# Shared-expert unit 5 moved into the overflow-turn loop, with new PSUM bank assignments and unit semaphore counts

A Trainium2 kernel in raw Bass, reviewed for correctness before it was run.

## The reference

~~~python
import numpy as np
import jax
import jax.numpy as jnp
def _softmax(x, axis=-1):
    return jax.nn.softmax(x, axis=axis)
def _gelu(x):
    return jax.nn.gelu(x, approximate=True)
def _silu(x):
    return jax.nn.silu(x)
def _sigmoid(x):
    return jax.nn.sigmoid(x)
def _layernorm(x, axis=-1, eps=1e-05):
    m = jnp.mean(x, axis=axis, keepdims=True)
    v = jnp.var(x, axis=axis, keepdims=True)
    return (x - m) / jnp.sqrt(v + eps)
def _scatter_add(tgt, idx, src, axis=0):
    return tgt.at[idx].add(src)
def _segment_sum(src, seg, n):
    return jax.ops.segment_sum(src, seg, n)
kernel_name = 'mk_xattn_ffn_d1_seqx_r8_1d90e1'
def setup_inputs(seed: int=0):
    np.random.seed(seed)
    _w = jnp.asarray
    def _rec_inputs():
        import jax
        import jax.numpy as jnp
        _rk = jax.random.key(seed)
        x = 0.5 + 0.2887 * jax.random.normal(jax.random.fold_in(_rk, 1), (4, 256, 256), jnp.float32)
        _lenS = 256 - jax.random.randint(jax.random.fold_in(_rk, 7), (4,), 0, max(1, 256 // 4) + 1, jnp.int32)
        _lenS2 = 256 - jax.random.randint(jax.random.fold_in(_rk, 8), (4,), 0, max(1, 256 // 4) + 1, jnp.int32)
        _ctx_512P = jax.random.normal(jax.random.fold_in(_rk, 11), (4, 16, 64), jnp.float32)
        _ctx_512c = jax.random.dirichlet(jax.random.fold_in(_rk, 511), 0.3 * jnp.ones((16,), jnp.float32), (4, 256))
        _ctx_512t = jnp.einsum('bsk,bkd->bsd', _ctx_512c, _ctx_512P)
        _ctx_512t = _ctx_512t * jax.lax.rsqrt(jnp.mean(jnp.square(_ctx_512t)) + 1e-12) * 0.953939
        ctx_512 = 7.22013e-05 + 1.00017 * (_ctx_512t + 0.3 * jax.random.normal(jax.random.fold_in(_rk, 611), (4, 256, 64), jnp.float32))
        _validS = jnp.arange(256)[None, :] < _lenS[:, None]
        _validS2 = jnp.arange(256)[None, :] < _lenS2[:, None]
        _causal = jnp.tril(jnp.ones((256, 256), dtype=bool))
        mask_SxS2_bk1 = jnp.broadcast_to(_validS2[0:1, :], (256, 256))
        mask_BxS2_bf0 = jnp.logical_not(jnp.ones((4, 256), dtype=bool))
        return (x, ctx_512, mask_SxS2_bk1, mask_BxS2_bf0)
    x, ctx_512, mask_SxS2_bk1, mask_BxS2_bf0 = _rec_inputs()
    def _L0_xattn_setup():
        import jax, jax.numpy as jnp
        import numpy as np
        B, S, H = (8, 256, 64)
        key = jax.random.key(seed)
        kq, kk, kqc, kwq, kwk = jax.random.split(key, 5)
        q = jax.random.normal(kq, (B, S, H), dtype=jnp.float32)
        k = jax.random.normal(kk, (B, S, H), dtype=jnp.float32)
        qc_score = jax.random.uniform(kqc, (B, S, S), dtype=jnp.float32)
        attn_mask = jnp.triu(jnp.ones((S, S), dtype=bool), k=1)
        key_padding_mask = jnp.zeros((B, S), dtype=bool)
        scale = 1.0 / np.sqrt(H)
        Wq = jax.random.normal(kwq, (H, H), dtype=jnp.float32) * scale
        Wk = jax.random.normal(kwk, (H, H), dtype=jnp.float32) * scale
        bq = jnp.zeros((H,), dtype=jnp.float32)
        bk = jnp.zeros((H,), dtype=jnp.float32)
        return {'q': q, 'k': k, 'attn_mask': attn_mask, 'key_padding_mask': key_padding_mask, 'qc_score': qc_score, 'Wq': Wq, 'bq': bq, 'Wk': Wk, 'bk': bk}
    _L0_xattn_all = _L0_xattn_setup()
    _L0_xattn_in = {k: v for k, v in _L0_xattn_all.items() if k in ('Wq', 'bq', 'Wk', 'bk')}
    del _L0_xattn_all
    def _L0_ffn_setup():
        import jax, jax.numpy as jnp
        import numpy as np
        B, T, D, E, F, K, ND = (2, 32, 256, 64, 64, 4, 4)
        H = F * K
        N_SHARED = 2
        key = jax.random.key(seed)
        ks = jax.random.split(key, 12)
        s = lambda k, shape: jax.random.normal(k, shape, jnp.float32) * 0.02
        x = jax.random.normal(ks[0], (B, T, D), jnp.float32)
        Wr = s(ks[1], (E, D))
        router_bias = jnp.zeros((E,), jnp.float32)
        affinity = s(ks[2], (E, ND))
        te_W1 = s(ks[3], (D // 2, D))
        te_b1 = jnp.zeros((D // 2,), jnp.float32)
        te_W2 = s(ks[4], (ND, D // 2))
        te_b2 = jnp.zeros((ND,), jnp.float32)
        Wg = s(ks[5], (E, D, F))
        Wu = s(ks[6], (E, D, F))
        Wd = s(ks[7], (E, F, D))
        Sg = s(ks[8], (N_SHARED, D, H))
        Su = s(ks[9], (N_SHARED, D, H))
        Sd = s(ks[10], (N_SHARED, H, D))
        return dict(x=x, Wr=Wr, router_bias=router_bias, affinity=affinity, te_W1=te_W1, te_b1=te_b1, te_W2=te_W2, te_b2=te_b2, Wg=Wg, Wu=Wu, Wd=Wd, Sg=Sg, Su=Su, Sd=Sd)
    _L0_ffn_all = _L0_ffn_setup()
    _L0_ffn_in = {k: v for k, v in _L0_ffn_all.items() if k in ('Wr', 'router_bias', 'affinity', 'te_W1', 'te_b1', 'te_W2', 'te_b2', 'Wg', 'Wu', 'Wd', 'Sg', 'Su', 'Sd')}
    del _L0_ffn_all
    return {'x': x, 'ctx_512': ctx_512, 'mask_SxS2_bk1': mask_SxS2_bk1, 'mask_BxS2_bf0': mask_BxS2_bf0, 'L0_xattn_Wq': _L0_xattn_in['Wq'], 'L0_xattn_bq': _L0_xattn_in['bq'], 'L0_xattn_Wk': _L0_xattn_in['Wk'], 'L0_xattn_bk': _L0_xattn_in['bk'], 'L0_ffn_Wr': _L0_ffn_in['Wr'], 'L0_ffn_router_bias': _L0_ffn_in['router_bias'], 'L0_ffn_affinity': _L0_ffn_in['affinity'], 'L0_ffn_te_W1': _L0_ffn_in['te_W1'], 'L0_ffn_te_b1': _L0_ffn_in['te_b1'], 'L0_ffn_te_W2': _L0_ffn_in['te_W2'], 'L0_ffn_te_b2': _L0_ffn_in['te_b2'], 'L0_ffn_Wg': _L0_ffn_in['Wg'], 'L0_ffn_Wu': _L0_ffn_in['Wu'], 'L0_ffn_Wd': _L0_ffn_in['Wd'], 'L0_ffn_Sg': _L0_ffn_in['Sg'], 'L0_ffn_Su': _L0_ffn_in['Su'], 'L0_ffn_Sd': _L0_ffn_in['Sd']}
def reference(x, ctx_512, mask_SxS2_bk1, mask_BxS2_bf0, L0_xattn_Wq, L0_xattn_bq, L0_xattn_Wk, L0_xattn_bk, L0_ffn_Wr, L0_ffn_router_bias, L0_ffn_affinity, L0_ffn_te_W1, L0_ffn_te_b1, L0_ffn_te_W2, L0_ffn_te_b2, L0_ffn_Wg, L0_ffn_Wu, L0_ffn_Wd, L0_ffn_Sg, L0_ffn_Su, L0_ffn_Sd):
    import jax
    import jax.numpy as jnp
    def _L0_xattn_ref(q, k, attn_mask, key_padding_mask, qc_score, Wq, bq, Wk, bk):
        import jax, jax.numpy as jnp
        import numpy as np
        B, S, H = (8, 256, 64)
        qp = jnp.einsum('bsh,oh->bso', q, Wq) + bq
        kp = jnp.einsum('bth,oh->bto', k, Wk) + bk
        scaling = jnp.asarray(float(H) ** (-0.5), dtype=qp.dtype)
        scores = jnp.einsum('bsh,bth->bst', qp, kp) * scaling
        scores = scores * qc_score
        mask = attn_mask[None, :, :] | key_padding_mask[:, None, :]
        scores = jnp.where(mask, -jnp.inf, scores)
        return jax.nn.softmax(scores, axis=-1)
    def _L0_ffn_ref(x, Wr, router_bias, affinity, te_W1, te_b1, te_W2, te_b2, Wg, Wu, Wd, Sg, Su, Sd):
        import jax, jax.numpy as jnp
        import numpy as np
        B, T, D, E, F, K, ND = (2, 32, 256, 64, 64, 4, 4)
        H = F * K
        N_SHARED = 2
        b, t, d = x.shape
        n = b * t
        flat = x.reshape(n, d)
        xm = x.mean(axis=1)
        h1 = jax.nn.gelu(xm @ te_W1.T + te_b1, approximate=False)
        task_dist = jax.nn.softmax(h1 @ te_W2.T + te_b2, axis=-1)
        dom = task_dist @ affinity.T
        logits = (flat @ Wr.T).reshape(b, t, E) + 0.5 * dom[:, None, :]
        logits = logits.reshape(n, E)
        scores = jax.nn.softmax(logits, axis=-1)
        _, topk_idx = jax.lax.top_k(logits + router_bias, K)
        topk_scores = jnp.take_along_axis(scores, topk_idx, axis=-1)
        topk_scores = topk_scores / (topk_scores.sum(-1, keepdims=True) + 1e-08)
        combine = jnp.zeros((n, E), x.dtype).at[jnp.arange(n)[:, None], topk_idx].add(topk_scores)
        g = jnp.einsum('nd,edf->enf', flat, Wg)
        u = jnp.einsum('nd,edf->enf', flat, Wu)
        h = jax.nn.silu(g) * u
        hw = h * combine.T[:, :, None]
        out = jnp.einsum('enf,efd->nd', hw, Wd)
        for i in range(Sg.shape[0]):
            sh = jax.nn.silu(flat @ Sg[i]) * (flat @ Su[i])
            out = out + sh @ Sd[i]
        return out.reshape(b, t, d)
    x = x + _L0_xattn_ref(ctx_512, ctx_512, mask_SxS2_bk1, mask_BxS2_bf0, _layernorm(x, axis=-1), L0_xattn_Wq, L0_xattn_bq, L0_xattn_Wk, L0_xattn_bk)
    x = x + _L0_ffn_ref(_layernorm(x, axis=-1), L0_ffn_Wr, L0_ffn_router_bias, L0_ffn_affinity, L0_ffn_te_W1, L0_ffn_te_b1, L0_ffn_te_W2, L0_ffn_te_b2, L0_ffn_Wg, L0_ffn_Wu, L0_ffn_Wd, L0_ffn_Sg, L0_ffn_Su, L0_ffn_Sd)
    return x
_drawn_inputs = setup_inputs
def setup_inputs(seed=0):
    import zlib
    import numpy as np
    out = dict(_drawn_inputs(seed))
    spreads = {'L0_xattn_bq': (0.0, 0.8),
     'L0_xattn_bk': (0.0, 0.8),
     'L0_ffn_router_bias': (0.0, 0.8),
     'L0_ffn_te_b1': (0.0, 2.0),
     'L0_ffn_te_b2': (0.0, 2.0)}
    factors = {'L0_ffn_Wr': 7.691,
     'L0_ffn_affinity': 8.0,
     'L0_ffn_te_W1': 182.265,
     'L0_ffn_te_W2': 8.0,
     'L0_ffn_Wg': 7.189,
     'L0_ffn_Wu': 7.097,
     'L0_ffn_Wd': 7.109,
     'L0_ffn_Sg': 6.796,
     'L0_ffn_Su': 6.7,
     'L0_ffn_Sd': 6.72}
    for name, (base, spread) in spreads.items():
        noise = np.random.default_rng([zlib.crc32(name.encode()), seed]).standard_normal(out[name].shape)
        drawn = base * np.exp(spread * noise) if base else spread * noise
        out[name] = jnp.asarray(drawn.astype(out[name].dtype))
    for name, factor in factors.items():
        out[name] = (out[name] * factor).astype(out[name].dtype)
    return out
~~~

## The kernel before

This version passed the check below.

Parts that the change does not touch are left out, as marked.

~~~python
from contextlib import ExitStack
import concourse.bass as bass
from concourse import mybir
F32 = mybir.dt.float32
F16 = mybir.dt.float16
BF16 = mybir.dt.bfloat16
I32 = mybir.dt.int32
U32 = mybir.dt.uint32
U8 = mybir.dt.uint8
ALU = mybir.AluOpType
ACT = mybir.ActivationFunctionType
AX = mybir.AxisListType
P = 128
B, S, D = 4, 256, 256
H = 64
E, F, K, ND = 64, 64, 4, 4
NSH, HSH = 2, 256
N = B * S
NT = N // P
TPB = S // P
DC = D // P
HB = P // 2
NP = E // 2
OT = 16
MAXOV = 32
NG = 2 * MAXOV
ND2 = (NP + OT) // 2
SLOTS = (NP + MAXOV) * P
STEP = N
NJ = NT * K
GJ = 2 * K
BIG = 1e30
SENTINEL = -3e38
CHOSEN = 3e38
ROUND = 12582912.0
SKIP = 5001.0
EPS = 1e-5
XD = 3
XB = 2 * XD
YD = 3
GROUP_W = DC * 2 * F + D // 2
G0, G1 = 0, DC * 2 * F
MASK_BANK = (2, 3, 0, 1)
LG_BANK = (4, 6)
NC = 12
SORT_AT = 5
EARLY_SETS = 4
ADD_ORDER = ([(i, k) for k in range(3) for i in range(3)] + [(0, 3), (3, 0), (4, 0)] + [(3, 1), (4, 1), (5, 0)]
             + [(5, 1), (6, 0), (7, 0)] + [(1, 3), (2, 3), (3, 2), (3, 3), (4, 2), (4, 3), (5, 2), (5, 3),
                                           (6, 1), (6, 2), (6, 3), (7, 1), (7, 2), (7, 3)])
SET_START = (0, 9, 12, 15, 18)
UNIT_AFTER = (8, 13, 16, 20)
UNIT_AT = 11
SHARED_AFTER = (25, 27, 28, 30)
def last_add(i):
    return max(n for n, (tile, _) in enumerate(ADD_ORDER) if tile == i)
EARLY = 3
DRAIN_UNIT = EARLY + 1
UNIT_BANKS = ((0, 1), (2, 3), (4, 6), (6, 7), (6, 7), (2, 3), (0, 1), (2, 3))
NR = NJ // GJ
def build_xattn_moe(nc, x, proj, amask, kmask, router, task, b2, rbias, shared, w, out):
    z_dram = nc.dram_tensor("z_rows", (N, D), F32, kind="Internal").ap()
    y_dram = nc.dram_tensor("y_slots", (SLOTS, D), I32, kind="Internal").ap()
    with ExitStack() as ctx:
        def sb(name, shape, dt=F32):
            return ctx.enter_context(nc.sbuf_tensor(name, shape, dt))
        def sem(name):
            return ctx.enter_context(nc.semaphore(name))
        w_sb = sb("w_sb", [P, E, GROUP_W])
        wgu_v = w_sb[:, :, G0:G1].rearrange("p e (c n) -> p e c n", c=DC)
        shared_sb = sb("shared_sb", [P, NSH * 2 * DC * HSH + NSH * DC * D])
        sgu_sb = shared_sb[:, 0:NSH * 2 * DC * HSH].rearrange("p (i g c h) -> p i g c h", i=NSH, g=2, c=DC)
        sd_sb = shared_sb[:, NSH * 2 * DC * HSH:].rearrange("p (q d) -> p q d", d=D)
        proj_sb = sb("proj_sb", [P, N + 2 * H + 2])
        router_sb = sb("router_sb", [P, DC * E + DC * P + ND + 1])
        wr_sb = router_sb[:, 0:DC * E].rearrange("p (c e) -> p c e", c=DC)
        te1_sb = router_sb[:, DC * E:DC * (E + P)].rearrange("p (c j) -> p c j", c=DC)
        te2_sb = router_sb[:, DC * (E + P):DC * (E + P) + ND]
        b1_sb = router_sb[:, DC * (E + P) + ND:]
        aff_sb = sb("aff_sb", [ND, E])
        b2_sb = sb("b2_sb", [B, ND])
        rb_sb = sb("rb_sb", [P, E])
        amask_sb = sb("amask_sb", [P, TPB, S], U8)
        kmask_sb = sb("kmask_sb", [B, S], U8)
        xs = sb("xs", [P, NT, D])
        z = sb("z", [P, NT, D])
        zT = sb("zT", [P, DC, N])
        hsh = sb("hsh", [P, NSH * DC, N])
        qc = hsh[:, 0:2, :].rearrange("p a n -> p (a n)").rearrange("p (i d) -> p i d", d=D)
        qkT = sb("qkT", [P, 2, N])
        sgu_v = qkT[:, :, :].rearrange("p a (r n) -> p a r n", r=2)
        sc = sb("sc", [P, 2, TPB, S])
        amask_bf = z[:, 4, :].bitcast(BF16)
        kmask_bf = z[0:B, 6, 0:S // 2].bitcast(BF16)
        xg = sb("xg", [P, XB, D])
        xgT = sb("xgT", [P, 2, 2, DC, P])
        sg = sb("sg", [P, 2, 2, F])
        hh = sb("hh", [P, 2, 2, 2, F])
        hT = sb("hT", [P, 2, 2, P])
        ysb = sb("ysb", [P, YD, 2, D])
        tok_now = sb("tok_now", [P, 2], U32)
        ident = sb("ident", [P, P])
        ident_bf = sb("ident_bf", [P, P], BF16)
        ones_bf = sb("ones_bf", [P, P], BF16)
        tri = sb("tri", [P, P], BF16)
        tri_less = sb("tri_less", [E, E], BF16)
        lanes = sb("lanes", [P, P, GJ], F16)
        pair_lanes = sb("pair_lanes", [P, P, GJ], F16)
        e_step = sb("e_step", [1, E], BF16)
        tok_no = sb("tok_no", [P, NT])
        st = sb("st", [P, NT, 6])
        mv1 = sb("mv1", [P, NT, 2])
        mv2 = sb("mv2", [P, NT, 2])
        rstd1 = sb("rstd1", [P, NT])
        rstd2 = sb("rstd2", [P, NT])
        nmr1 = sb("nmr1", [P, NT])
        nmr2 = sb("nmr2", [P, NT])
        veps = sb("veps", [P, 2, NT])
        mhalf = sb("mhalf", [P, NT])
        smin = sb("smin", [P, NT])
        ssum = sb("ssum", [P, NT])
        skeep = sb("skeep", [P, NT])
        rinv = sb("rinv", [P, NT])
        zsum = sb("zsum", [P, DC, B])
        h1 = sb("h1", [P, B])
        warm = sb("warm", [1, 2])
        tl = sb("tl", [B, 4, ND])
        ts_ = sb("ts_", [B, 4])
        tdT = sb("tdT", [ND, B])
        lb = proj_sb[:, 0:NT * (E + 4)].rearrange("p (i e) -> p i e", i=NT)
# ... lines 131 to 174 left out
        banks = ctx.enter_context(nc.psum_tensor("pb", [P, 8, 512], F32))
# ... lines 176 to 201 left out
        logit_sb, lmax_ok, lsub_ok, lexp_ok = sem("logit_sb"), sem("lmax_ok"), sem("lsub_ok"), sem("lexp_ok")
        unit_ps, unit_sb, unit_h = sem("unit_ps"), sem("unit_sb"), sem("unit_h")
        got = [sem(f"got{n}") for n in range(XB)]
        xT_ps, xT_sb, tok_set, gu_ps, silu_ok, h_ok, hT_ps, hT_sb, y_ps, y_sb = (
# ... lines 206 to 220 left out
        def y_buffer(n):
            b = n % NC
            return z[:, b, :] if b < NT else xg[:, 2 + b - NT, :]
        units = [(0, 0, 0), (0, 0, 1), (0, 1, 0), (1, 0, 0), (1, 1, 0), (0, 1, 1), (1, 0, 1), (1, 1, 1)]
        block = ctx.enter_context(nc.Block())
        @block.sync
        def _(sp):
# ... lines 228 to 254 left out
            for d in range(ND2):
                sp.wait_ge(y_sb, d + 1)
                store(slice(2 * d * P, 2 * (d + 1) * P), d % YD).then_inc(y_out[d % YD], 16)
                if d == 0:
                    sp.wait_ge(at_ok, 2)
                if d < OT + 2 and d % 2 == 0:
                    pair = experts_of(slice(2 * d, 2 * d + 4))
                if d < OT + 2:
# ... lines 263 to 384 left out
        def _(act):
# ... lines 386 to 431 left out
            for half in range(2):
                act.wait_ge(lb_ok, 2 + half)
                a.activation(logit[:, 4 * half:4 * half + 4, :],
                             pb[LG_BANK[half]][:, 0:4 * E].rearrange("p (i e) -> p i e", e=E), ACT.Identity).then_inc(logit_sb, 1)
            act.wait_ge(lsub_ok, 1)
            a.activation(logit[:, :, :], logit[:, :, :], ACT.Exp).then_inc(lexp_ok, 1)
            def unit(n):
                act.wait_ge(unit_ps, n + 1)
                if n >= 2:
                    act.wait_ge(unit_h, n - 1)
                gate_bank, up_bank = UNIT_BANKS[n]
                a.activation(sgu_v[:, 0, n % 2, :], pb[gate_bank][:, :], ACT.Silu).then_inc(unit_sb, 1)
                if n < EARLY:
                    a.activation(sgu_v[:, 1, n % 2, :], pb[up_bank][:, :], ACT.Identity).then_inc(unit_sb, 1)
            def value(r, of_tile, with_no, base):
                act.wait_ge(onehot, 2 * (base + r) + 1)
                for c in range(GJ // K):
                    i = r * GJ // K + c
                    a.activation(with_no[:, :, c * K:(c + 1) * K], of_tile[:, :, c * K:(c + 1) * K], ACT.Identity,
                                 scale=tok_no[:, i:i + 1]).then_inc(valued, 1)
            for r in range(NR):
                value(r, first_oh[:, 0, r, :, :], first_oh[:, 1, r, :, :], 0)
            for n in range(EARLY):
                unit(n)
            def gate(d, n):
                act.wait_ge(gu_ps, d + 1)
                a.activation(sg[:, n, :, :], pb[2 + n][:, 0:4 * F].rearrange("p (i f) -> p i f", i=2)[:, :, 0:F], ACT.Silu).then_inc(silu_ok, 1)
            def evac_hT(d, n):
                act.wait_ge(hT_ps, d + 1)
                a.activation(hT[:, n, :, :], pb[2 + n][:, 256:512].rearrange("p (i n) -> p i n", i=2), ACT.Identity).then_inc(hT_sb, 1)
            def evac_y(d, ring):
                act.wait_ge(y_ps, d + 1)
                for i in range(2):
                    ins = a.activation(ysb[:, ring, i, :].rearrange("p (h c) -> p h c", h=2), banks[:, 4:6, i * P:(i + 1) * P], ACT.Identity)
                ins.then_inc(y_sb, 1)
            def free_y(d):
                if d >= YD:
                    act.wait_ge(y_out[d % YD], 16 * (d // YD))
            n_turns = turn_count(act)
            for d in range(ND2):
                if d >= 2:
                    act.wait_ge(h_ok, d - 1)
                gate(d, d % 2)
                if d >= 1:
                    if d >= 3:
                        act.wait_ge(y_ps, d - 2)
                    evac_hT(d - 1, (d - 1) % 2)
                if d >= 2:
                    free_y(d - 2)
                    evac_y(d - 2, (d - 2) % YD)
                if d < NR:
                    if d >= 2:
                        act.wait_ge(listed, NR + d - 1)
                    value(d, oh_tile[:, d % 2, :, :], oh_val[:, d % 2, :, :], NR)
                if d == UNIT_AT + 7:
                    unit(EARLY)
            act.wait_ge(y_ps, ND2 - 2)
            evac_hT(ND2 - 1, (ND2 - 1) % 2)
            for d in range(ND2 - 2, ND2):
                free_y(d)
                evac_y(d, d % YD)
            with act.Fori(0, n_turns) as turn:
                d, n, ring = turn + ND2, ND2 % 2, ND2 % YD
                act.wait_ge(h_ok, d)
                gate(d, n)
                act.wait_ge(y_ps, d)
                evac_hT(d, n)
                act.wait_ge(y_out[ring], turn * 16 + 16 * (ND2 // YD))
                evac_y(d, ring)
                act.wait_ge(y_out[1], 16 * ((ND2 - 2) // YD + 1))
                act.wait_ge(y_out[2], 16 * ((ND2 - 3) // YD + 1))
            act.wait_ge(y_out[ND2 % YD], n_turns * 16 + 16 * (ND2 // YD))
            a.activation(warm[:, 1:2], warm[:, 0:1], ACT.Identity).then_inc(y_sb, YD)
            for n in range(EARLY + 1, len(units)):
                unit(n)
        @block.vector
        def _(dve):
            v = nc.vector
            v.memset(xg[:, :, :], 0.0).then_inc(zeroed, 1)
            v.memset(group_e[:, :], 0).then_inc(at_ok, 1)
            v.memset(tok_over[:, MAXOV:], 0).then_inc(tok_step, 1)
            def stats(b):
                t = slice(TPB * b, TPB * (b + 1))
                dve.wait_ge(ld_x[b], 16)
                for i in range(TPB * b, TPB * (b + 1)):
                    v.bn_stats(st[:, i, :], xs[:, i, :]).then_inc(stat1, 1)
                for i in range(TPB * b, TPB * (b + 1)):
                    dve.wait_ge(stat1, i + 1)
                    v.bn_aggr(mv1[:, i, :], st[:, i, :]).then_inc(mv1_ok, 1)
                dve.wait_ge(mv1_ok, TPB * (b + 1))
                v.tensor_scalar(veps[:, 0, t], mv1[:, t, 1], EPS, None, ALU.add).then_inc(var1, 1)
            def shift1(b):
                t = slice(TPB * b, TPB * (b + 1))
                dve.wait_ge(rstd1_ok, b + 1)
                v.scalar_tensor_tensor(nmr1[:, t], mv1[:, t, 0], -1.0, rstd1[:, t], ALU.mult, ALU.mult).then_inc(nmr1_ok, 1)
            def scores(b):
                sl = sc[:, b % 2, :, :]
                dve.wait_ge(score_ps, b + 1)
                dve.wait_ge(qc_ok, TPB * (b + 1))
                if b >= 2:
                    dve.wait_ge(x1_ok, TPB * (b - 1))
                v.scalar_tensor_tensor(sl, pb[4 + b][:, :].rearrange("p (c t) -> p c t", c=TPB), -(float(H) ** -0.5),
                                       qc[:, TPB * b:TPB * (b + 1), :], ALU.mult, ALU.mult).then_inc(score_x, 1)
                dve.wait_ge(score_x, b + 1)
                dve.wait_ge(mask_ps, b + 1)
                for c in range(TPB):
                    i = TPB * b + c
                    v.tensor_tensor_reduce(sc[:, b % 2, c, :], sc[:, b % 2, c, :], pb[MASK_BANK[b]][:, c * S:(c + 1) * S], 1.0, -SENTINEL,
                                           ALU.add, ALU.min, smin[:, i:i + 1]).then_inc(score_m, 1)
            def finish(b):
                t = slice(TPB * b, TPB * (b + 1))
                dve.wait_ge(exp_ok, TPB * (b + 1))
                v.scalar_tensor_tensor(skeep[:, t], smin[:, t], 0.5 * BIG, ssum[:, t], ALU.is_lt, ALU.mult).then_inc(keep_ok, 1)
                dve.wait_ge(keep_ok, b + 1)
                v.reciprocal(rinv[:, t], skeep[:, t]).then_inc(rinv_ok, 1)
                dve.wait_ge(rinv_ok, b + 1)
                for c in range(TPB):
                    i = TPB * b + c
                    v.scalar_tensor_tensor(xs[:, i, :], sc[:, b % 2, c, :], rinv[:, i:i + 1], xs[:, i, :],
                                           ALU.mult, ALU.add).then_inc(x1_ok, 1)
                if b == B - 1:
                    shift2(B - 2)
                for c in range(TPB):
                    i = TPB * b + c
                    dve.wait_ge(x1_ok, i + 1)
                    v.bn_stats(st[:, i, :], xs[:, i, :]).then_inc(stat2, 1)
                for c in range(TPB):
                    i = TPB * b + c
                    dve.wait_ge(stat2, i + 1)
                    v.bn_aggr(mv2[:, i, :], st[:, i, :]).then_inc(mv2_ok, 1)
                dve.wait_ge(mv2_ok, TPB * (b + 1))
                v.tensor_scalar(veps[:, 1, t], mv2[:, t, 1], EPS, None, ALU.add).then_inc(var2, 1)
            def shift2(b):
                t = slice(TPB * b, TPB * (b + 1))
                dve.wait_ge(rstd2_ok, b + 1)
                v.scalar_tensor_tensor(nmr2[:, t], mv2[:, t, 0], -1.0, rstd2[:, t], ALU.mult, ALU.mult).then_inc(nmr2_ok, 1)
            stats(0)
            stats(1)
            shift1(0)
            stats(2)
            shift1(1)
            stats(3)
            scores(0)
            shift1(2)
            scores(1)
# ... lines 577 to 708 left out
            def weights_of_choices():
# ... lines 710 to 717 left out
                v.tensor_tensor(wgt[:, :].rearrange("p (i k) -> p i k", k=K), pk,
                                zden[:, 0, :].unsqueeze(2).broadcast_to([P, NT, K]), ALU.mult).then_inc(w_step, 1)
            def unit(n):
                i, hc, blk = units[n]
                dve.wait_ge(unit_sb, 2 * n + 2 if n < EARLY else EARLY + n + 1)
                u = sgu_v[:, 1, n % 2, :] if n < EARLY else pb[UNIT_BANKS[n][1]][:, :]
                v.tensor_tensor(hsh[:, 2 * i + hc, blk * 512:(blk + 1) * 512], sgu_v[:, 0, n % 2, :], u,
                                ALU.mult).then_inc(unit_h, 1)
            def sort_keys():
                v.memset(keys[:, :, K:], SENTINEL).then_inc(key_ok, 1)
# ... lines 728 to 758 left out
            n_turns = turn_count(dve)
            for n in range(EARLY - 1):
                unit(n)
            def evac_xT(d, n):
                dve.wait_ge(xT_ps, d + 1)
# ... lines 764 to 770 left out
            evac_xT(0, 0)
            unit(EARLY - 1)
            evac_xT(1, 1)
            for d in range(ND2):
# ... lines 775 to 806 left out
                if d == SORT_AT + 2 + (NJ + 2) // 3:
                    weights_of_choices()
                if d == UNIT_AT + 8:
                    unit(EARLY)
            with dve.Fori(0, n_turns) as turn:
                d, n = turn + ND2, ND2 % 2
                dve.wait_ge(gu_ps, d)
                evac_xT(d, n)
                v.tensor_copy(tok_now[:, :], tok_over[:, bass.ds(turn * 2 + (OT + 2), 2)]).then_inc(tok_set, 1)
                dve.wait_ge(hT_ps, d)
                hidden(d, n)
            def add_choice(n):
                i, k = ADD_ORDER[n]
                earlier = [m for m in range(n) if ADD_ORDER[m][0] == i]
                dve.wait_ge(back[n % NC], 16 * (n // NC + 1))
                if earlier:
                    dve.wait_ge(mixed, earlier[-1] + 1)
                if n == NJ - 1:
                    dve.wait_ge(shared_in, NT)
                j = i * K + k
                v.scalar_tensor_tensor(xs[:, i, :], y_buffer(n), wgt[:, j:j + 1], xs[:, i, :], ALU.mult, ALU.add).then_inc(mixed, 1)
            def add_shared(i):
                dve.wait_ge(down_ps, 2 * (i // 2) + 2)
                dve.wait_ge(mixed, min(last_add(i) + 1, NJ - 1))
                v.tensor_tensor(xs[:, i, :], pb[4 + i // 2][:, i % 2 * D:(i % 2 + 1) * D], xs[:, i, :], ALU.add).then_inc(shared_in, 1)
            dve.wait_ge(w_step, 5)
            for n in range(NJ):
                add_choice(n)
                if n in UNIT_AFTER:
                    unit(EARLY + 1 + UNIT_AFTER.index(n))
                if n in SHARED_AFTER:
                    at = SHARED_AFTER.index(n)
                    add_shared(2 * at)
                    add_shared(2 * at + 1)
        @block.tensor
        def _(pe):
            t = nc.tensor
            pe.wait_ge(ld_proj, 16)
            for blk in range(2):
                t.matmul(pb[blk][:, :], proj_sb[0:H, N:N + 2 * H], proj_sb[0:H, blk * 512:(blk + 1) * 512],
                         start=True, stop=True).then_inc(proj_ps, 1)
            for b in range(B):
                pe.wait_ge(qk_sb, 2 * (b // 2 + 1))
                for c in range(TPB):
                    q0 = b * S + c * P
                    ins = t.matmul(pb[4 + b][:, c * S:(c + 1) * S], qkT[0:H, 0, q0:q0 + P], qkT[0:H, 1, b * S:(b + 1) * S],
                                   start=True, stop=True)
                ins.then_inc(score_ps, 1)
                if b == 0:
                    pe.wait_ge(ident_ok, 2)
                    pe.wait_ge(mask_bf, 2)
                t.matmul(pb[MASK_BANK[b]][:, :], ident_bf[:, :], amask_bf, start=True, stop=False, skip_group_check=True)
                t.matmul(pb[MASK_BANK[b]][:, :].rearrange("p (c s) -> p c s", c=TPB), ident_bf[0:B, b:b + 1].broadcast_to([B, P]),
                         kmask_bf.unsqueeze(1).broadcast_to([B, TPB, S]), start=False, stop=True,
                         skip_group_check=True).then_inc(mask_ps, 1)
            pe.wait_ge(const_ok, 9)
            def logits(b):
                pe.wait_ge(zT_sb, DC * (b + 1))
                if b == 0:
                    pe.wait_ge(ld_router, 16)
                if b % 2 == 0:
                    pe.wait_ge(score_x, LG_BANK[b // 2] - 3)
                for c in range(TPB):
                    i = TPB * b + c
                    for h in range(DC):
                        t.matmul(pb[LG_BANK[b // 2]][:, i % 4 * E:(i % 4 + 1) * E], zT[:, h, i * P:(i + 1) * P], wr_sb[:, h, :],
                                 start=(i % 4 == 0 and h == 0), stop=False, skip_group_check=True)
            def unit(n, g, halves=(0, 1)):
                i, hc, blk = units[n]
                if n == 0 and g == 0 and 0 in halves:
                    pe.wait_ge(ld_shared, 16)
                if n >= EARLY + 2:
                    pe.wait_ge(unit_h, n - 1)
                for h in halves:
                    ins = t.matmul(pb[UNIT_BANKS[n][g]][:, :], sgu_sb[:, i, g, h, hc * P:(hc + 1) * P],
                                   zT[:, h, blk * 512:(blk + 1) * 512], start=(h == 0), stop=(h == DC - 1),
                                   skip_group_check=True)
                if g and 1 in halves:
                    ins.then_inc(unit_ps, 1)
            for b in range(B):
                pe.wait_ge(z_ok, TPB * (b + 1))
                pe.wait_ge(score_m, TPB * (MASK_BANK.index(b) + 1))
                for h in range(DC):
                    for c in range(TPB):
                        i = TPB * b + c
                        ins = t.transpose(pb[b][:, h * S + c * P:h * S + (c + 1) * P], z[:, i, h::DC], ident[:, :])
                ins.then_inc(zT_ps, 1)
                if b >= 1:
                    logits(b - 1)
            pe.wait_ge(zT_sb, DC * B)
            pe.wait_ge(score_x, B)
            for h in range(DC):
                ins = t.matmul(pb[5][:, 0:B], te1_sb[:, h, :], zsum[:, h, :], start=(h == 0), stop=(h == DC - 1))
            ins.then_inc(h1_ps, 1)
            pe.wait_ge(h1_ok, 1)
            t.matmul(pb[5][0:B, 16:16 + ND], h1[:, :], te2_sb, start=True, stop=True).then_inc(tl_ps, 1)
            logits(B - 1)
            pe.wait_ge(task_dve, 5)
            t.transpose(pb[5][0:ND, 32:32 + B], tl[:, 2, :], ident[0:B, 0:B]).then_inc(td_ps, 1)
            pe.wait_ge(tdT_ok, 1)
            pe.wait_ge(ld_task, 16)
            for b in range(B):
                ins = t.matmul(pb[LG_BANK[b // 2]][:, b % 2 * TPB * E:(b % 2 + 1) * TPB * E].rearrange("p (i e) -> p i e", e=E),
                               tdT[:, b:b + 1].broadcast_to([ND, P]), aff_sb[:, :].unsqueeze(1).broadcast_to([ND, TPB, E]),
                               start=False, stop=(b % 2 == 1), skip_group_check=True)
                if b % 2:
                    ins.then_inc(logit_ps, 1)
            unit(0, 0, (0,))
            pe.wait_ge(step_ok, 1)
            pe.wait_ge(score_x, B)
            t.matmul(pb[7][:, :].rearrange("p (i e) -> p i e", e=E), ones_bf[0:1, :],
                     e_step[:, :].unsqueeze(1).broadcast_to([1, NT, E]), start=True, stop=False, skip_group_check=True)
            pe.wait_ge(chosen_ok, 2)
            t.matmul(pb[7][:, :], tri[:, :], chosen[:, :, :].rearrange("p i e -> p (i e)"), start=False, stop=False, skip_group_check=True)
            for i in range(NT - 1):
                ins = t.matmul(pb[7][:, (i + 1) * E:].rearrange("p (i e) -> p i e", e=E), ones_bf[:, :],
                               chosen[:, i, :].unsqueeze(1).broadcast_to([P, NT - 1 - i, E]),
                               start=False, stop=(i == NT - 2), skip_group_check=True)
            ins.then_inc(rank_ps, 1)
            pe.wait_ge(logit_sb, 2)
            for i in range(NT):
                ins = t.matmul(pb[5][0:E, 0:P], chosen[:, i, :], ones_bf[:, :], start=(i == 0), stop=(i == NT - 1))
            ins.then_inc(count_ps, 1)
            unit(0, 0, (1,))
            unit(0, 1)
            def list_tokens(r, with_no, of_lane, base, col):
                pe.wait_ge(onehot, 2 * (base + r + 1))
                pe.wait_ge(valued, 2 * (base + r + 1))
                for j in range(GJ):
                    ins = t.matmul(pb[6][:, col:col + with_no.shape[1]], of_lane[:, :, j], with_no[:, :, j],
                                   start=(r == 0 and j == 0), stop=(r == NR - 1 and j == GJ - 1), skip_group_check=True)
                ins.then_inc(listed, 1)
            for r in range(NR):
                list_tokens(r, first_oh[:, 1, r, :, :], first_lane[:, r, :, :], 0, 128)
            pe.wait_ge(need_ok, 3)
            pe.wait_ge(code_ok, 1)
            t.matmul(pb[7][:, :].rearrange("p (i e) -> p i e", e=E), need_bf[:, :],
                     tri_less[:, :].unsqueeze(1).broadcast_to([E, NT, E]),
                     start=False, stop=True, skip_group_check=True).then_inc(base_ps, 1)
            t.matmul(pb[5][0:E, 256:257], tri[0:E, 0:E], need_bf[:, 0:1], start=True, stop=True, skip_group_check=True)
            t.matmul(pb[5][0:1, 260:261], need_bf[:, 0:1], ones_bf[0:E, 0:1], start=True, stop=True,
                     skip_group_check=True).then_inc(base_ps, 1)
            unit(1, 0)
            unit(1, 1)
            def split_x(d, n, ring):
                for i in range(2):
                    for h in range(DC):
                        ins = t.transpose(pb[n][:, (i * DC + h) * P:(i * DC + h + 1) * P], xg[:, 2 * ring + i, h::DC], ident[:, :])
                ins.then_inc(xT_ps, 1)
# ... lines 956 to 978 left out
            def x_here(d):
                for i in range(2):
                    pe.wait_ge(got[2 * (d % XD) + i], 16 * (d // XD + 1))
            pe.wait_ge(tok_step, 3)
            unit(2, 0)
            unit(2, 1)
            n_turns = turn_count(pe)
            pe.wait_ge(unit_sb, 4)
            x_here(0)
            split_x(0, 0, 0)
            x_here(1)
            split_x(1, 1, 1)
            pe.wait_ge(unit_h, EARLY)
            for d in range(ND2):
                pe.wait_ge(xT_sb, d + 1)
                if d >= 2:
                    pe.wait_ge(hT_sb, d - 1)
                if d < NP // 2:
                    if d % 2 == 0:
                        pe.wait_ge(ld_w[d // 2], 16)
                else:
                    pe.wait_ge(ld_over[d - NP // 2], 64)
                gate_up(d, d % 2, entry_of(d))
                if d >= 1:
                    pe.wait_ge(h_ok, d)
                    turn_h(d - 1, (d - 1) % 2)
                if d + 2 < ND2:
                    x_here(d + 2)
                    split_x(d + 2, d % 2, (d + 2) % XD)
                else:
                    if d == ND2 - 2:
                        pe.wait_ge(unit_h, DRAIN_UNIT)
                    unit(DRAIN_UNIT, 0, (d - ND2 + 2,))
                if d >= 2:
                    pe.wait_ge(hT_sb, d - 1)
                    if d >= 3:
                        pe.wait_ge(y_sb, d - 2)
                    down(d - 2, d % 2, entry_of(d - 2))
                if d == 0:
                    pe.wait_ge(cmp_ok, 2)
                    pe.wait_ge(slot_ok, 1)
                    t.matmul(pb[7][0:1, 0:NG], ones_bf[0:E, 0:1], cmp[:, :], start=True, stop=True,
                             skip_group_check=True).then_inc(expert_ps, 1)
                if 1 <= d <= NR:
                    list_tokens(d - 1, oh_val[:, (d - 1) % 2, :, :], oh_lane[:, (d - 1) % 2, :, :], NR, 192)
                if d == UNIT_AT:
                    pe.wait_ge(tok_step, 5)
                    pe.wait_ge(set_ok, 2)
                if UNIT_AT <= d < UNIT_AT + 8 and (d - UNIT_AT) % 2 == 0:
                    unit(EARLY, (d - UNIT_AT) // 4, ((d - UNIT_AT) // 2 % 2,))
                if d == SORT_AT + 2:
                    pe.wait_ge(sort_ok, NT + 1)
                    t.transpose(pb[7][0:NJ, 0:P], slot_e[:, 0, :], ident[:, :]).then_inc(last_ps, 1)
                if d == SORT_AT + 4:
                    pe.wait_ge(last_ok, 1)
                    t.matmul(pb[7][0:1, P:P + NJ], last_slot, ident[0:NJ, 0:NJ], start=True, stop=True,
                             skip_group_check=True).then_inc(row_ps, 1)
            unit(DRAIN_UNIT, 1, (0,))
            pe.wait_ge(h_ok, ND2)
            turn_h(ND2 - 1, (ND2 - 1) % 2)
            unit(DRAIN_UNIT, 1, (1,))
            for d in range(ND2 - 2, ND2):
                pe.wait_ge(hT_sb, d + 1)
                pe.wait_ge(y_sb, d)
                down(d, d % 2, entry_of(d))
            with pe.Fori(0, n_turns) as turn:
                d, n = turn + ND2, ND2 % 2
                for i in range(2):
                    pe.wait_ge(got[2 * (ND2 % XD) + i], turn * 16 + 16 * (ND2 // XD + 1))
                pe.wait_ge(xT_sb, d)
                split_x(d, n, ND2 % XD)
                pe.wait_ge(ld_over[OT // 2], turn * 64 + 64)
                pe.wait_ge(hT_sb, d)
                pe.wait_ge(xT_sb, d + 1)
                gate_up(d, n, 2 * OT)
                pe.wait_ge(h_ok, d + 1)
                turn_h(d, n)
                pe.wait_ge(turns_step, 3)
                pe.wait_ge(hT_sb, d + 1)
                pe.wait_ge(y_sb, d)
                down(d, n, 2 * OT)
            end = n_turns + ND2
            pe.wait_ge(xT_sb, end)
            pe.wait_ge(hT_sb, end)
            def shared_out(i):
                for q in range(NSH * DC):
                    ins = t.matmul(pb[4 + i // 2][:, i % 2 * D:(i % 2 + 1) * D], hsh[:, q, i * P:(i + 1) * P], sd_sb[:, q, :],
                                   start=(q == 0), stop=(q == NSH * DC - 1), skip_group_check=True)
                ins.then_inc(down_ps, 1)
            for n in range(DRAIN_UNIT + 1, len(units)):
                unit(n, 0)
                unit(n, 1)
            pe.wait_ge(unit_h, 5)
            pe.wait_ge(y_sb, end)
            for i in range(NT // 2):
                shared_out(i)
            pe.wait_ge(unit_h, len(units))
            for i in range(NT // 2, NT):
                shared_out(i)
def kernel(x, ctx_512, mask_SxS2_bk1, mask_BxS2_bf0, L0_xattn_Wq, L0_xattn_bq, L0_xattn_Wk, L0_xattn_bk,
           L0_ffn_Wr, L0_ffn_router_bias, L0_ffn_affinity, L0_ffn_te_W1, L0_ffn_te_b1, L0_ffn_te_W2,
           L0_ffn_te_b2, L0_ffn_Wg, L0_ffn_Wu, L0_ffn_Wd, L0_ffn_Sg, L0_ffn_Su, L0_ffn_Sd):
    import numpy as np
    import concourse.bacc as bacc
    from concourse.bass_utils import run_bass_kernel_spmd
    def by_feature(w):
        return w.reshape(P, DC, -1)
    sgu = np.stack([np.stack([by_feature(L0_ffn_Sg[i]), by_feature(L0_ffn_Su[i])], 1) for i in range(NSH)], 1)
    sd = L0_ffn_Sd.reshape(NSH * DC, P, D).transpose(1, 0, 2)
    arrays = {
        "x": x.reshape(N, D),
        "proj": np.concatenate([ctx_512.reshape(N, H).T, L0_xattn_Wq.T, L0_xattn_Wk.T,
                                L0_xattn_bq[:, None], L0_xattn_bk[:, None]], 1),
        "amask": mask_SxS2_bk1,
        "kmask": mask_BxS2_bf0,
        "router": np.concatenate([by_feature(L0_ffn_Wr.T).reshape(P, -1), by_feature(L0_ffn_te_W1.T).reshape(P, -1),
                                  L0_ffn_te_W2.T, L0_ffn_te_b1[:, None]], 1),
        "task": L0_ffn_affinity.T,
        "b2": L0_ffn_te_b2,
        "rbias": L0_ffn_router_bias,
        "shared": np.concatenate([sgu.reshape(P, -1), sd.reshape(P, -1)], 1),
        "w": np.concatenate([np.stack([L0_ffn_Wg.reshape(E, P, DC, F), L0_ffn_Wu.reshape(E, P, DC, F)], 3).reshape(E, P, -1),
                             L0_ffn_Wd.reshape(E, F, 2, D // 2).transpose(0, 2, 1, 3).reshape(E, P, -1)], 2),
    }
    arrays = {k: np.ascontiguousarray(v) for k, v in arrays.items()}
    nc = bacc.Bacc("TRN2", target_bir_lowering=False, num_devices=1)
    aps = {k: nc.dram_tensor(f"in_{k}", v.shape, mybir.dt.from_np(v.dtype), kind="ExternalInput").ap() for k, v in arrays.items()}
    out = nc.dram_tensor("out", (N, D), F32, kind="ExternalOutput").ap()
    build_xattn_moe(nc, *aps.values(), out)
    r = run_bass_kernel_spmd(nc, [{f"in_{k}": v for k, v in arrays.items()}], core_ids=[0])
    return r.results[0]["out"].reshape(B, S, D)
~~~

## The change

The shared-expert gate and up products are cut into eight units that fill idle TensorE time. This version issues unit 5 (`LOOP_UNIT`) inside the runtime overflow loop, where TensorE otherwise waits for transposes and weights. It recomputes the same product each turn and signals it once, on the first matmul of unit 6, because matmuls finish in program order. The bank table is redrawn for the new schedule, and ScalarE evacuates `DRAIN_UNIT` before it waits for the last output stores.

~~~diff
--- before.py
+++ after.py
@@ -55,9 +55,10 @@
 def last_add(i):
     return max(n for n, (tile, _) in enumerate(ADD_ORDER) if tile == i)
 EARLY = 3
 DRAIN_UNIT = EARLY + 1
-UNIT_BANKS = ((0, 1), (2, 3), (4, 6), (6, 7), (6, 7), (2, 3), (0, 1), (2, 3))
+LOOP_UNIT = DRAIN_UNIT + 1
+UNIT_BANKS = ((0, 1), (2, 3), (4, 6), (6, 7), (6, 7), (0, 2), (1, 3), (6, 7))
 NR = NJ // GJ
 def build_xattn_moe(nc, x, proj, amask, kmask, router, task, b2, rbias, shared, w, out):
     z_dram = nc.dram_tensor("z_rows", (N, D), F32, kind="Internal").ap()
     y_dram = nc.dram_tensor("y_slots", (SLOTS, D), I32, kind="Internal").ap()
@@ -499,11 +500,12 @@
                 act.wait_ge(y_out[ring], turn * 16 + 16 * (ND2 // YD))
                 evac_y(d, ring)
                 act.wait_ge(y_out[1], 16 * ((ND2 - 2) // YD + 1))
                 act.wait_ge(y_out[2], 16 * ((ND2 - 3) // YD + 1))
+            unit(DRAIN_UNIT)
             act.wait_ge(y_out[ND2 % YD], n_turns * 16 + 16 * (ND2 // YD))
             a.activation(warm[:, 1:2], warm[:, 0:1], ACT.Identity).then_inc(y_sb, YD)
-            for n in range(EARLY + 1, len(units)):
+            for n in range(LOOP_UNIT, len(units)):
                 unit(n)
         @block.vector
         def _(dve):
             v = nc.vector
@@ -874,15 +876,17 @@
             def unit(n, g, halves=(0, 1)):
                 i, hc, blk = units[n]
                 if n == 0 and g == 0 and 0 in halves:
                     pe.wait_ge(ld_shared, 16)
-                if n >= EARLY + 2:
-                    pe.wait_ge(unit_h, n - 1)
+                if n == LOOP_UNIT + 2 and g == 0:
+                    pe.wait_ge(unit_h, DRAIN_UNIT + 1)
                 for h in halves:
                     ins = t.matmul(pb[UNIT_BANKS[n][g]][:, :], sgu_sb[:, i, g, h, hc * P:(hc + 1) * P],
                                    zT[:, h, blk * 512:(blk + 1) * 512], start=(h == 0), stop=(h == DC - 1),
                                    skip_group_check=True)
-                if g and 1 in halves:
+                    if n == LOOP_UNIT + 1 and g == 0 and h == 0:
+                        ins.then_inc(unit_ps, 1)
+                if n != LOOP_UNIT and g and 1 in halves:
                     ins.then_inc(unit_ps, 1)
             for b in range(B):
                 pe.wait_ge(z_ok, TPB * (b + 1))
                 pe.wait_ge(score_m, TPB * (MASK_BANK.index(b) + 1))
@@ -1046,12 +1050,14 @@
                 for i in range(2):
                     pe.wait_ge(got[2 * (ND2 % XD) + i], turn * 16 + 16 * (ND2 // XD + 1))
                 pe.wait_ge(xT_sb, d)
                 split_x(d, n, ND2 % XD)
+                unit(LOOP_UNIT, 0)
                 pe.wait_ge(ld_over[OT // 2], turn * 64 + 64)
                 pe.wait_ge(hT_sb, d)
                 pe.wait_ge(xT_sb, d + 1)
                 gate_up(d, n, 2 * OT)
+                unit(LOOP_UNIT, 1)
                 pe.wait_ge(h_ok, d + 1)
                 turn_h(d, n)
                 pe.wait_ge(turns_step, 3)
                 pe.wait_ge(hT_sb, d + 1)
@@ -1064,9 +1070,9 @@
                 for q in range(NSH * DC):
                     ins = t.matmul(pb[4 + i // 2][:, i % 2 * D:(i % 2 + 1) * D], hsh[:, q, i * P:(i + 1) * P], sd_sb[:, q, :],
                                    start=(q == 0), stop=(q == NSH * DC - 1), skip_group_check=True)
                 ins.then_inc(down_ps, 1)
-            for n in range(DRAIN_UNIT + 1, len(units)):
+            for n in range(LOOP_UNIT + 1, len(units)):
                 unit(n, 0)
                 unit(n, 1)
             pe.wait_ge(unit_h, 5)
             pe.wait_ge(y_sb, end)
~~~

## The check

The check is the build for the chip, then a run in the instruction-level simulator with its race detector on. The run must end, and the outputs must be finite and agree with the reference within bounds. The ways it can end:

A. it passes
B. a data race: two accesses to the same memory (SBUF, PSUM or DRAM) that nothing orders, a PSUM bank conflict among them
C. a semaphore race: a wait that different increments can meet, or an increment or clear that is not ordered with a wait and can change what the wait sees
D. deadlock or hang: instructions wait on each other for ever, whether the build finds the cycle, the simulator stops, or the run times out
E. NaN or inf turns up in an output or on the way
F. wrong values: finite, but they differ from the reference by more than the check allows
G. a read of memory that was never written or still holds another tile's data, or an access out of bounds
H. the build refuses the kernel: no space, an operand or instruction that the hardware rules do not allow, or a check of the builder such as low-precision accumulation
I. the chip stops the program with an error

## The review, before the run

**PSUM banks in the overflow loop (least trusted).** `ND2 = (NP + OT) // 2` is (32 + 16) // 2 = 24. In every turn `d, n = turn + ND2, ND2 % 2` therefore gives n = 0. The turn uses `pb[0]` for the transposed tokens and `pb[2]` for gate, up and hidden transpose. Banks 1 and 3 are the idle ones. The new table gives unit 5 the pair `(0, 2)`.

- **Gate, bank 0.** `split_x(d, n, ND2 % XD)` writes four 128-column transposes, filling all 512 columns of `pb[0]`, and increments `xT_ps`. The next line, `unit(LOOP_UNIT, 0)`, writes the same 512 columns. VectorE reaches `evac_xT(d, n)` after `dve.wait_ge(xT_ps, d + 1)`, and those transposes are what it must collect.
  - The only wait on that evacuation is `pe.wait_ge(xT_sb, d + 1)`, which comes after the unit's matmuls. `pe.wait_ge(xT_sb, d)` before `split_x` covers only the previous tile.
  - `unit` waits only for `n == 0` and `n == LOOP_UNIT + 2`, so n = 5 waits for nothing. The TensorE write and the VectorE read are unordered.
- **Up, bank 2.** `gate_up(d, n, 2 * OT)` leaves its result where ScalarE's `gate` reads `pb[2 + n][:, 0:4 * F]`, which is `pb[2]`. `unit(LOOP_UNIT, 1)` overwrites the whole bank before `pe.wait_ge(h_ok, d + 1)`. This is a second unordered pair.
  - Even with lucky timing, `turn_h(d, n)` then puts the hidden transpose into columns 256:512 of `pb[2]`, where ScalarE's `evac_hT` reads it. Half of unit 5's up product would be lost before VectorE reads it after the loop.

The PSUM page of the Trainium skill says that TensorE writing while another engine accesses the same bank and quadrant is a collision, not something the hardware arbitrates. A race detector should report the bank 0 pair on the first turn.

**Trip count.** `turn_count` is not shown. If the loop's body never ran, unit 5 would never be computed, and ScalarE would take stale `pb[0]`, giving finite wrong values. ScalarE's last waits on `y_out[1]` and `y_out[2]` sit only inside the loop, ahead of the final `then_inc(y_sb, YD)`. That suggests at least one turn always runs.

**Unit semaphores, safe.**
- `unit_ps`: units 0 to 4 give 5. Unit 5 adds nothing inside the loop. Unit 6's first matmul makes 6, its last makes 7, and unit 7 makes 8. ScalarE's `unit_ps >= n + 1` fits. Signalling unit 5 through a later matmul is sound, since the TensorE page of the skill has matmuls start and complete in program order.
- `unit_sb`: the three early units give 6, then one each, so VectorE's `EARLY + n + 1` fits.
- `unit_h`: unit 7 reuses banks 6 and 7 and waits for `DRAIN_UNIT + 1` = 5, so unit 4 is out of them.

**Other banks, safe.** Unit 6 in `(1, 3)` starts after `pe.wait_ge(xT_sb, end)` and `pe.wait_ge(hT_sb, end)`. Unit 4 in `(6, 7)` still waits for `unit_h` 4. `shared_out` still waits for `y_sb` at `end` before using banks 4 and 5, and for all eight units before banks 6 and 7.

**SBUF scratch, safe.** `sgu_v[:, 0, n % 2, :]` alternates, and ScalarE waits for `unit_h >= n - 1` before reuse. Unit 5 reads only `zT` and `sgu_sb`, which nothing shown writes in the loop.

**Deadlock, safe.** ScalarE's earlier `unit(DRAIN_UNIT)` needs `unit_ps` 5, produced before TensorE enters its loop, and `unit_h` 3, long past. TensorE's wait for `unit_h` 5 needs VectorE's unit 4 after add 8. The gathers behind that add depend on ScalarE's `y_sb` signal and stores, none of which waits for unit 7. No cycle appears.

**Build and numerics.** Shapes, dtypes and the 512-column limit are unchanged. Recomputing each turn with `start=(h == 0)` is harmless in a bank that is really free.

Chances: A 3%, B 87%, C 1%, D 2%, E 1%, F 5%, G 0.5%, H 0.5%, I 0%.
Forecast: B

## The result

The version failed with a data race.

~~~text
PsumBankConflict: PSUM bank conflict (core 0): DVE READ(pb) and the earlier PE WRITE(pb) both use PSUM bank 0, partitions 0-31, and nothing orders them: the earlier instruction is PE instruction #699 and engine DVE is only synchronized with PE instructions through #697. Two engines may not access one 2048-byte PSUM bank within the same 32-partition quadrant at the same time, reads included and whether or not their bytes overlap (here partitions 0-127 on PE and 0-127 on DVE): the bank is one single-ported RAM per partition and the hardware does not arbitrate. On trn2 the NEFF runs to completion and NRT reports TRAINIUM_NC_ERROR_TYPE_PSUM_COLLISION (NRT_EXEC_COMPLETED_WITH_ERR, code 1004), a colliding read can return corrupted data and a colliding Activation or DVE write is mostly dropped; measured for every pairing of a PE write, an Activation read or write and a DVE read or write in one block, clean across quadrants and across banks. Order the two with a semaphore wait, or put them on different banks. (neuron-cc's scheduler fences such pairs, in a pass concourse does not run; Tile serializes the accesses to each PSUM bank.)
Prior Instruction I-3001 :  PE Matmult out=[dt.float32@pb_set:[[4096, 128], [1, 512]]] in=[dt.float32@zT_set+1536:[[2048, 128], [1, 512]], dt.float32@shared_sb_set+384:[[3072, 128], [1, 128]]] start_tensor_calc=False stop_tensor_calc=True tile_size=(128, 128) tile_position=(0, 0) 
Current Instruction I-1896 : DVE TensorCopy wait:S[xT_ps]>=R[DVE_tmp_1893] out=[dt.float32@xgT_set:[[1024, 128], [1, 512]]] in=[dt.float32@pb_set:[[4096, 128], [1, 512]]]  update:S[xT_sb]++1
~~~

## The repair

A later version passed the same check. Against the failing version:

~~~diff
--- before.py
+++ after.py
@@ -51,19 +51,19 @@
 SET_START = (0, 9, 12, 15, 18)
 UNIT_AFTER = (8, 13, 16, 20)
 UNIT_AT = 11
 SHARED_AFTER = (25, 27, 28, 30)
 def last_add(i):
     return max(n for n, (tile, _) in enumerate(ADD_ORDER) if tile == i)
 EARLY = 3
 DRAIN_UNIT = EARLY + 1
 LOOP_UNIT = DRAIN_UNIT + 1
-UNIT_BANKS = ((0, 1), (2, 3), (4, 6), (6, 7), (6, 7), (0, 2), (1, 3), (6, 7))
+UNIT_BANKS = ((0, 1), (2, 3), (4, 6), (6, 7), (6, 7), (1, 3), (0, 2), (6, 7))
 NR = NJ // GJ
 def build_xattn_moe(nc, x, proj, amask, kmask, router, task, b2, rbias, shared, w, out):
     z_dram = nc.dram_tensor("z_rows", (N, D), F32, kind="Internal").ap()
     y_dram = nc.dram_tensor("y_slots", (SLOTS, D), I32, kind="Internal").ap()
     with ExitStack() as ctx:
         def sb(name, shape, dt=F32):
             return ctx.enter_context(nc.sbuf_tensor(name, shape, dt))
         def sem(name):
             return ctx.enter_context(nc.semaphore(name))
~~~

## Why

The fault is the bank pair of unit 5 in the new table, `(0, 2)`, together with the place where that unit is now issued.

`ND2 = (NP + OT) // 2` is (32 + 16) // 2 = 24, so `d, n = turn + ND2, ND2 % 2` gives n = 0 in every turn. A turn therefore works in `pb[0]` for the transposed tokens and in `pb[2]`, where ScalarE's `gate` and `evac_hT` read. Unit 5 was put on exactly these two banks.

The order on TensorE in a turn is:

1. `split_x(d, n, ND2 % XD)` fills the 512 columns of bank 0. Its last transpose increments `xT_ps`.
2. `unit(LOOP_UNIT, 0)` follows at once and writes the same 512 columns with two matmuls. For n = 5 `unit` contains no wait.
3. Only afterwards comes `pe.wait_ge(xT_sb, d + 1)`, the wait for VectorE to have taken the tokens out.

VectorE's copy waits for `xT_ps`, which says nothing about the matmuls after the transposes. The wait before `split_x`, `pe.wait_ge(xT_sb, d)`, covers only the previous tile.

The message matches this pair.

- **Prior instruction.** It reads `zT_set+1536`, which is 1024 + 512, hence h = 1 and blk = 1. It reads `shared_sb_set+384`, which is 256 + 128, hence i = 0, gate, h = 1, hc = 1. That is unit 5, `(0, 1, 1)`, second gate matmul, into bank 0.
- **Current instruction.** It is the 512-column copy from bank 0 to `xgT` that updates `xT_sb`. Its wait value is held in a register, which fits the runtime loop.
- **Numbers.** VectorE is ordered with TensorE through #697 and the matmul is #699. This fits #697 being the last transpose and #698 the first gate matmul, though the message does not print those two.

By reading, bank 2 has the same trouble: `unit(LOOP_UNIT, 1)` writes it right after `gate_up(d, n, 2 * OT)`, before `pe.wait_ge(h_ok, d + 1)`. The run stopped at bank 0 and did not show this pair.

The repair is one line. It swaps the pairs of units 5 and 6, giving `(1, 3), (0, 2)`.

- **Bank 1 for unit 5's gate.** Its last user is tile 23. `pe.wait_ge(xT_sb, d)`, at least 24, stands before the unit and has that tile evacuated.
- **Bank 3 for unit 5's up.** `pe.wait_ge(h_ok, ND2)` and the `hT_sb` waits before and inside the turn put tile 23's readers behind it.
- **Further turns.** By the lines shown, no turn reads or writes banks 1 and 3 otherwise, so a repeated turn just recomputes the product. After the loop ScalarE reads the gate half, when unit 6's first matmul has brought `unit_ps` to 6, and VectorE then reads the up half from PSUM after `unit_sb`.
- **Banks 0 and 2 for unit 6.** It starts after `pe.wait_ge(xT_sb, end)` and `pe.wait_ge(hT_sb, end)`, and after the last turn's `h_ok` wait, so the loop's readers have finished.

This cures the fault: the conflicting accesses now lie in different banks, and no data is overwritten before it is read. No wait or count changed, so the semaphore scheme of the failing version was sound as far as this check shows.

The evidence does not settle how many turns run. `turn_count`, `gate_up` and `turn_h` are among the omitted lines. The banks of the last two are inferred from ScalarE's reads.

## On a chip

Yes, it would do harm. The PSUM page of the Trainium skill reports that a TensorE write meeting a VectorE read in one bank and quadrant is not arbitrated, raises a collision error (status 1004) and mostly gives the reader wrong data. By the code, even accesses that missed each other in time could spoil the result, because unit 5's gate matmul can replace the transposed tokens before VectorE copies them; no run on a chip is shown.

## The review in hindsight

The review was right, and the step that decided it was arithmetic: `ND2` = 24, so n = 0, so the loop's own banks are 0 and 2, and "Banks 1 and 3 are the idle ones." It then checked the order of the waits and saw that "The only wait on that evacuation is `pe.wait_ge(xT_sb, d + 1)`, which comes after the unit's matmuls." The tool reported exactly that pair, a VectorE copy from bank 0 against unit 5's gate matmul, and the repair moves unit 5 to the banks the review called idle.

Its clearance of the semaphore counts held too: the repaired version passes with every wait and increment unchanged.

At least one statement goes further than the run shows. The bank 2 pair rests on reading alone, with `gate_up` and `turn_h` inferred from ScalarE's side.

## What to carry to other kernels

When work is moved into a loop, work out with numbers which PSUM banks the loop body itself uses in every trip, and check that the moved work's banks are neither among them nor still awaited by a reader from before the loop. An unrolled section that alternates banks by parity may have a loop tail fixed on one parity, so at most one half of the pair can be free, and that half's last readers in the unrolled section still have to be waited for. A consumer's wait on a producer's semaphore does not cover matmuls issued after that increment; before writing a bank again, find the wait on each of its last readers above the write in the writing engine's code. The PSUM rule is per bank and quadrant and includes reads.
